# A change to a kernel

A Trainium2 kernel in raw Bass. Each change is traced through the code before it is run; then its result is given, and at the end why.

## The inputs

From the reference program:

~~~python
kernel_name = 'mk_adaln_d1_jaxref_r4_b2df3d'
~~~

The reference program's inputs, by name, type and shape:

~~~text
L0_attn_x: float32 [2, 2048, 256]
L0_attn_Wq: float32 [256, 256]
L0_attn_bq: float32 [256]
L0_attn_Aq: float32 [8, 256]
L0_attn_Bq: float32 [256, 8]
L0_attn_Wk: float32 [256, 256]
L0_attn_bk: float32 [256]
L0_attn_Ak: float32 [8, 256]
L0_attn_Bk: float32 [256, 8]
L0_attn_Wv: float32 [256, 256]
L0_attn_bv: float32 [256]
L0_attn_Av: float32 [8, 256]
L0_attn_Bv: float32 [256, 8]
L0_attn_Wo: float32 [256, 256]
L0_attn_bo: float32 [256]
L0_attn_Ao: float32 [8, 256]
L0_attn_Bo: float32 [256, 8]
L0_ffn_gate_w: float32 [8, 256]
L0_ffn_shared_gate: float32 [512, 256]
L0_ffn_shared_up: float32 [512, 256]
L0_ffn_shared_down: float32 [256, 512]
L0_ffn_r_gate: float32 [8, 512, 256]
L0_ffn_r_up: float32 [8, 512, 256]
L0_ffn_r_down: float32 [8, 256, 512]
L0_c: float32 [2, 256]
L0_wmod: float32 [256, 1536]
~~~

## The kernel

This version passes the check below. Parts that the changes do not touch are left out, as marked.

~~~python
from contextlib import ExitStack
import numpy as np
import concourse.bass as bass
from concourse import mybir
F32 = mybir.dt.float32
BF16 = mybir.dt.bfloat16
U32 = mybir.dt.uint32
ALU = mybir.AluOpType
ACT = mybir.ActivationFunctionType
AX = mybir.AxisListType
P = 128
B, S, D = 2, 2048, 256
H, DH = 16, 16
R = 8
LORA_SCALE = 2.0
F, E = 512, 8
T = B * S
HALF = D // P
FC = F // P
CH = 512
NCH = T // CH
CPB = S // CH
TPC = CH // P
NT = T // P
KT = S // P
NH = B * H
# ... lines 27 to 41 stand in the diff
        eng.wait_ge(semaphore, n)
class Region:
    def __init__(self, nc, start, end):
        self.nc, self.at, self.end = nc, start, end
    def __call__(self, name, shape, dt=F32):
        size = int(np.prod(shape[1:])) * (2 if dt == BF16 else 4)
        t = self.nc.alloc_sbuf_tensor_at(name, shape, dt, offset=self.at)
        self.at += -(-size // 32) * 32
        assert self.at <= self.end, name
        return t
class Steps:
    def __init__(self, eng, sem):
        self.eng, self.sem, self.count, self.loop = eng, sem, 0, None
# ... lines 55 to 58 left out
    def turns(self, index, per):
        self.loop, self.first = index * per, self.count
    def close(self, trips, per):
        assert self.count == self.first + per, (self.count, self.first, per)
        self.count, self.loop = self.first + trips * per, None
def buffers(name, shape, dt, region, n=2):
    return [region(f"{name}{i}", shape, dt) for i in range(n)]
def block_kernel(nc, io, out):
    with ExitStack() as ctx:
        names = {}
        def sem(name):
            names[name] = ctx.enter_context(nc.semaphore(name))
            return names[name]
        ps = ctx.enter_context(nc.psum_tensor("ps", [P, 8, 512], F32))
        def scratch(name, shape, dt=F32):
# ... lines 74 to 83 stand in the diff
        experts_at = top - expert_bytes
        held = Region(nc, -(-nc.sbuf_base // 32) * 32, experts_at)
        ident = held("ident", [P, P])
        before = held("before", [P, P])
        eps = held("eps", [P, 1])
        woT = held("woT", [P, HALF, D])
        gateT = held("gateT", [P, HALF, E])
        rowmod = held("rowmod", [P, B, 4, D])
        gbo = held("gbo", [P, B, D])
        wgT = held("wgT", [P, HALF, F])
# ... lines 94 to 100 stand in the diff
        r = Region(nc, stage_at, experts_at)
        v_all = r("v_all", [P, NT, D])
        qs = buffers("qs", [P, S], BF16, r, NB)
        ks = buffers("ks", [P, S], BF16, r, NB)
# ... lines 105 to 110 stand in the diff
        r = Region(nc, experts_at, top)
        cT = r("cT", [P, HALF, B])
# ... lines 113 to 119 left out
        bqk = r("bqk", [P, 4])
# ... lines 121 to 123 left out
        colmod = r("colmod", [P, 2, HALF, B])
        gtmp = r("gtmp", [P, 3, B, 2, D])
# ... lines 126 to 137 stand in the diff
        rdT = r("rdT", [P, E, FC, D])
        r = Region(nc, stage_at, experts_at)
        h2T = r("h2T", [P, HALF, T])
        after_h2T = r.at
        o_in = buffers("o_in", [P, HALF, CH], F32, r)
        l_in = buffers("l_in", [P, HALF, CH], F32, r)
        x_in = buffers("x_in", [P, TPC, D], F32, r)
# ... lines 145 to 150 stand in the diff
        r = Region(nc, after_h2T, experts_at)
        onehot = r("onehot", [P, NT, E])
        ra = r("ra", [P, NT, E])
        rb = r("rb", [P, NT, E])
        rt = r("rt", [P, NT, E])
        rmax = r("rmax", [P, NT])
        rix = r("rix", [P, NT])
        score = r("score", [P, NT])
        slot = r("slot", [P, NT], U32)
        cmp8 = r("cmp8", [P, E, NT])
        segs = r("segs", [P, 4, E])
# ... lines 162 to 186 stand in the diff
        s_const = sem("s_const")
        s_shared = sem("s_shared")
# ... lines 189 to 194 left out
        s_mod = sem("s_mod")
# ... lines 196 to 198 left out
        s_norm = sem("s_norm")
        s_xn_free = sem("s_xn_free")
# ... lines 201 to 208 stand in the diff
        s_ones = sem("s_ones")
        s_vs = sem("s_vs")
# ... lines 211 to 213 left out
        s_mrows = [sem(f"s_mrows{p}") for p in range(NB)]
        s_score = sem("s_score")
        s_exp_free = sem("s_exp_free")
        s_prob_free = sem("s_prob_free")
        s_head = sem("s_head")
# ... lines 219 to 224 stand in the diff
        s_xb = sem("s_xb")
        s_x1 = sem("s_x1")
# ... lines 227 to 235 left out
        s_lg = sem("s_lg")
        s_oh = sem("s_oh")
# ... lines 238 to 246 stand in the diff
        s_gu_free = sem("s_gu_free")
# ... lines 248 to 253 stand in the diff
        s_egu = sem("s_egu")
        s_esig = sem("s_esig")
# ... lines 256 to 261 left out
        s_cx = [sem(f"s_cx{u}") for u in range(NG)]
        s_cy = [sem(f"s_cy{u}") for u in range(NG)]
        s_out = sem("s_out")
        s_ost = [sem(f"s_ost{u}") for u in range(NG)]
        def hold(eng):
            eng.sem_inc(s_hold, 1)
# ... lines 268 to 274 left out
        rows = lambda dram, t, n: dram[bass.ds(t * P, n * P), :].rearrange("(t p) d -> p t d", p=P)
        def setup_sync(sp):
            for dst, src in const_loads:
                sp.dma_start(dst[:], src).then_inc(s_const, 16)
            for dst, name in ((wgT, "wgT"), (wuT, "wuT"), (wdT, "wdT")):
                sp.dma_start(dst[:], io[name]).then_inc(s_shared, 16)
# ... lines 281 to 303 left out
        def setup_vector(dve, step):
# ... lines 305 to 308 left out
            dve.tensor_copy(cB[:], cS[:].unsqueeze(3).to_broadcast([P, HALF, B, P])).then_inc(s_crow, 1)
# ... lines 310 to 312 left out
            for m in range(4):
                dst = wqkv[:, m] if m < 3 else woT[:]
# ... lines 315 to 328 left out
            dve.tensor_tensor(gbo[:], rowmod[:, :, 0, :], bo_row[:].unsqueeze(1).to_broadcast([P, B, D]), ALU.mult)
            dve.wait_ge(s_mcol, 1)
            step(dve.tensor_copy(colmod[:].rearrange("p v k b -> p (v k b)"), ps[:, 0, 0:2 * HALF * B]))
            dve.tensor_scalar(colmod[:, 1], colmod[:, 1], 1.0, None, ALU.add).then_inc(s_mod, 1)
        def project_sync(sp):
# ... lines 334 to 345 stand in the diff
                for u in range(2):
                    sp.wait_ge(s_norm, 2 * i + u + 1)
                    load(2 * i + u + 2, u)
                    store(2 * i + u, i // 2, (i % 2) * 2 + u)
            for g in range(NCH - 2, NCH):
                store(g, g // CPB, g % CPB)
        def project_tensor(pe):
            pe.sem_inc(s_xn_free, AHEAD)
            pe.sem_inc(s_v, 1)
            def turn(g, u):
                pe.wait_ge(s_norm, g + 1)
                pe.wait_ge(s_hT, g)
                for k in range(HALF):
                    for t in range(TPC):
                        mm = pe.transpose(ps[:, k, t * P:(t + 1) * P], xn[u][:, t, k * P:(k + 1) * P], ident[:])
                mm.then_inc(s_xn_free, 1)
# ... lines 362 to 368 stand in the diff
                    mm.then_inc(s_unit, 1)
                for t in range(TPC):
# ... lines 371 to 375 left out
            pe.wait_ge(s_mod, 1)
            turn(0, 0)
            with pe.Fori(0, NCH // 2 - 1) as i:
                for u in range(2):
                    turn(2 * i + u + 1, 1 - u)
                    proj(2 * i + u, u)
            turn(NCH - 1, 1)
            proj(NCH - 2, 0)
# ... lines 384 to 391 stand in the diff
                act.activation(std[:], mv[:, :, 1], ACT.Sqrt, bias=eps[:, 0:1]).then_inc(s_std, 1)
            def modulate(g, u, b):
                act.wait_ge(s_xn_free, AHEAD + g + 1)
                for k in range(HALF):
                    a = act.activation(hT[u][:, k, :], ps[:, k, :], ACT.Identity,
# ... lines 397 to 409 stand in the diff
            with act.Fori(0, NCH // 2 - 1) as i:
                for u in range(2):
                    root(2 * i + u + 1)
                    act.wait_ge(s_v, 1 + TPC * (2 * i + u))
                    modulate(2 * i + u + 1, 1 - u, (i * 2 + u + 1) // CPB)
                    take(2 * i + u)
            root(NCH - 1)
            act.wait_ge(s_v, 1 + TPC * (NCH - 2))
            modulate(NCH - 1, 1, B - 1)
# ... lines 419 to 425 stand in the diff
                for t in range(TPC):
                    st = dve.bn_stats(stats[:, t, :], x_t[u][:, t, :])
                step(st)
                hold(dve)
# ... lines 430 to 433 left out
                step(dve.reciprocal(std[:], std[:]))
                dve.wait_ge(s_xn_free, g + 1)
                for t in range(TPC):
                    a = dve.tensor_scalar(xn[u][:, t, :], x_t[u][:, t, :], mv[:, t, 0:1], std[:, t:t + 1],
# ... lines 438 to 456 stand in the diff
                    norm(2 * i + u + 1, 1 - u, i + u)
                    cut(2 * i + u)
            step.close(NCH // 2 - 1, per)
# ... lines 460 to 473 stand in the diff
                    for group, part, n in runs:
# ... lines 475 to 479 left out
                        sp.dma_start(tile[group * DH:(group + n) * DH, :],
                                     src[:, bass.ds(num(h) * DH, DH), :]).then_inc(s_stack[p], 16)
# ... lines 482 to 487 left out
            def head_store(h):
                sp.wait_ge(s_head, num(h) + 1)
                sp.dma_start(o_dram[bass.ds(num(h), 1)].squeeze(0), head_out[:]).then_inc(s_hstore, 16)
            def turn(h, last):
                if last >= 2:
                    sp.wait_ge(s_score, 2 * KT * num(h))
                    stack(plus(h, 2))
                head_store(plus(h, -1))
                if last >= 1:
# ... lines 497 to 505 stand in the diff
            with sp.Fori(0, trips) as i:
                for u in range(NB):
                    turn((i, 1 + u), 2)
            for n in range(1 + NB * trips, NH):
                turn((0, n), NH - 1 - n)
            head_store((0, NH - 1))
# ... lines 512 to 518 stand in the diff
                if k == 0:
                    pe.wait_ge(s_stack[p], 96 * (nth(h) + 1))
                if k < RING:
                    pe.wait_ge(s_ring, MAXIMA * num(h))
                else:
                    pe.wait_ge(s_ring, MAXIMA * num(h) + k - RING + 1)
                pe.matmul(ps[:, 4 + k % RING, :], qs[p][0:ROWS, t * P:(t + 1) * P],
                          ks[p][0:ROWS, c * CH:(c + 1) * CH], start=True, stop=True).then_inc(s_max, 1)
            def turn_maxima(h):
                pe.wait_ge(s_neg, num(h) + 1)
                pe.transpose(ps[0:KT, 4 + UNITS % RING, 0:P], mneg[:, :], ident[:]).then_inc(s_max, 1)
            def scores(h, kt, half):
                p = buf(h)
                if kt == 0 and half == 0:
                    pe.wait_ge(s_mrows[p], 32 * (nth(h) + 2))
                pe.wait_ge(s_exp_free, 2 * KT * num(h) + 2 * kt + half + 1)
                for c in range(2):
                    q = (2 * half + c) * CH
                    mm = pe.matmul(ps[:, 2 * half + c, :], ks[p][0:ROWS + 2, kt * P:(kt + 1) * P],
                                   qs[p][0:ROWS + 2, q:q + CH], start=True, stop=True)
                mm.then_inc(s_score, 1)
            def weigh(h, kt):
                if kt == 0:
                    pe.wait_ge(s_vs, num(h) + 1)
                    pe.wait_ge(s_head, num(h))
                pe.wait_ge(s_exp_free, AHEAD + 2 * KT * num(h) + 2 * kt + 2)
                for j in range(CPB):
# ... lines 546 to 576 stand in the diff
                for k in range(UNITS):
                    dve.wait_ge(s_max, MAXIMA * n + k + 1)
                    dve.tensor_reduce(mx[:, k // CPB, k % CPB:k % CPB + 1], ps[:, 4 + k % RING, :], AX.X,
                                      ALU.max).then_inc(s_ring, 1)
                dve.wait_ge(s_ring, MAXIMA * n + UNITS)
                dve.tensor_reduce(mneg[:], mx[:], AX.X, ALU.max, negate=True).then_inc(s_neg, 1)
                dve.wait_ge(s_max, MAXIMA * n + UNITS + 1)
                dve.wait_ge(s_mrows[buf(h)], 32 * (nth(h) + 1))
                turned = ps[0:KT, 4 + UNITS % RING, 0:P]
                step(dve.tensor_copy(mb[buf(h)][:, 0, :], turned))
                dve.tensor_tensor(mb[buf(h)][:, 1, :], turned, mb[buf(h)][:, 0, :],
                                  ALU.subtract).then_inc(s_ring, 1)
            for p in range(NB):
                dve.sem_inc(s_mrows[p], 32)
# ... lines 591 to 597 left out
        def attend_scalar(act):
            act.sem_inc(s_exp_free, AHEAD)
            act.sem_inc(s_hstore, 16)
            def exps(n, kt):
                act.wait_ge(s_prob_free, KT * n + kt + 1)
                for half in range(2):
                    act.wait_ge(s_score, 2 * KT * n + 2 * kt + half + 1)
# ... lines 605 to 607 left out
            def head_copy(n):
                act.wait_ge(s_prob_free, AHEAD + KT * (n + 1))
                act.wait_ge(s_hstore, 16 * (n + 1))
                act.copy(head_out[:], ps[:, 7, :]).then_inc(s_head, 1)
            for kt in range(KT):
                exps(0, kt)
            with act.Fori(1, NH) as n:
                for kt in range(KT):
                    exps(n, kt)
                    if kt == 0:
                        head_copy(n - 1)
            head_copy(NH - 1)
        def attend_gpsimd(pool, step):
            for p in range(NB):
                step(pool.memset(ks[p][ROWS:ROWS + 2, :], 1.0))
                step(pool.memset(vs[p][:], 0.0))
                step(pool.memset(vs[p][:, :, DH:DH + 1], 1.0))
            pool.sem_inc(s_ones, 1)
            pool.wait_ge(s_vbank_free, AHEAD + NT)
            def stage(h):
                n = num(h)
                pool.tensor_copy(vs[buf(h)][:, :, 0:DH],
# ... lines 630 to 654 stand in the diff
                sp.wait_ge(s_x1, g + 1)
                sp.dma_start(rows(x1_dram, g * TPC, TPC), x1[u][:]).then_inc(s_x1st[u], 16)
                sp.wait_ge(s_h2, g + 1)
                sp.dma_start(rows(h2_dram, g * TPC, TPC), h2[u][:]).then_inc(s_h2st[u], 16)
            load(0, 0, 0, 0)
# ... lines 660 to 667 left out
        def merge_tensor(pe):
            pe.sem_inc(s_h2_free, AHEAD)
            pe.wait_ge(s_exp_free, AHEAD + 2 * KT * NH)
            pe.wait_ge(s_ring, MAXIMA * NH)
# ... lines 672 to 679 left out
            def turn(g, u):
                pe.wait_ge(s_h2, g + 1)
                pe.wait_ge(s_h2T, g + 1)
                for k in range(HALF):
                    for t in range(TPC):
                        mm = pe.transpose(ps[:, 2 + k, t * P:(t + 1) * P], h2[u][:, t, k * P:(k + 1) * P], ident[:])
                mm.then_inc(s_h2_free, 1)
                pe.wait_ge(s_h2T, g + 2)
                pe.wait_ge(s_lg, g + 1)
                for t in range(TPC):
                    for k in range(HALF):
                        mm = pe.matmul(ps[:, 4, t * E:(t + 1) * E], h2Tc[u][:, k, t * P:(t + 1) * P],
                                       gateT[:, k, :], start=(k == 0), stop=(k == 1))
                mm.then_inc(s_lgp, 1)
            out_proj(0, 0)
            with pe.Fori(0, NCH // 2 - 1) as i:
                for u in range(2):
                    out_proj(2 * i + u + 1, 1 - u)
                    turn(2 * i + u, u)
            out_proj(NCH - 1, 1)
            turn(NCH - 2, 0)
            turn(NCH - 1, 1)
# ... lines 702 to 708 stand in the diff
                dve.wait_ge(s_x1st[u], 16 * (nth + 1))
                step(dve.tensor_tensor(x1[u][:], ps[:, 0:2, :].rearrange("p c (t d) -> p (c t) d", d=D),
                                       rowmod[:, bass.ds(b, 1), 0, :].to_broadcast([P, TPC, D]), ALU.mult))
# ... lines 712 to 724 left out
                dve.wait_ge(s_h2st[u], 16 * (nth + 1))
                for t in range(TPC):
                    a = dve.tensor_scalar(h2[u][:, t, :], x1[u][:, t, :], mv2[:, t, 0:1], std2[:, t:t + 1],
                                          ALU.subtract, ALU.mult)
                a.then_inc(s_n2, 1)
# ... lines 730 to 737 stand in the diff
                    divide(2 * i + u + 1, 1 - u, i + u)
                    residual(2 * i + u, u, i, i // 2)
            step.close(NCH // 2 - 1, per)
# ... lines 741 to 743 left out
        def merge_gpsimd(pool, step):
            def bias(g, u, nth, b):
                pool.wait_ge(s_oin[u], 80 * (nth + 1))
# ... lines 747 to 767 left out
        def merge_scalar(act):
            act.sem_inc(s_h2T, 1)
            act.sem_inc(s_lg, 1)
            with act.Fori(0, NCH // 2) as i:
                for u in range(2):
                    g = 2 * i + u
                    act.wait_ge(s_var2, g + 1)
                    act.activation(std2[:], mv2[:, :, 1], ACT.Sqrt, bias=eps[:, 0:1]).then_inc(s_std2, 1)
                    act.wait_ge(s_h2_free, AHEAD + g + 1)
# ... lines 777 to 781 left out
                    act.copy(logits[:, bass.ds(TPC * g, TPC), :].rearrange("p t e -> p (t e)"),
                             ps[:, 4, 0:TPC * E]).then_inc(s_lg, 1)
        def route_vector(dve, step):
# ... lines 785 to 807 left out
            need, p, q, at = (segs[:, k, :] for k in range(4))
# ... lines 809 to 825 left out
            dve.tensor_scalar(tile_e[:], tile_f[:], float(E - 1), None, ALU.min).then_inc(s_route, 1)
# ... lines 827 to 831 left out
        def route_scalar(act):
            act.wait_ge(s_oh, 1)
            act.activation(score[:], rmax[:], ACT.Sigmoid).then_inc(s_sig, 1)
        def shared_sync(sp):
            sp.wait_ge(s_route, 1)
            for u in range(2):
                sp.wait_ge(s_h2st[u], 16 * (NCH // 2 + 1))
# ... lines 839 to 889 stand in the diff
            pe.wait_ge(s_lg, NCH + 1)
            def gate_up(g):
                for fc in range(FC):
                    pe.wait_ge(s_gu_free, FC * g + fc + 1)
                    for w, bank in ((wgT, 2 + 2 * (fc % 2)), (wuT, 3 + 2 * (fc % 2))):
# ... lines 895 to 898 left out
            def down(g, u):
                pe.wait_ge(s_gu_free, AHEAD + FC * (g + 1))
                pe.wait_ge(s_x2, g + 1)
# ... lines 902 to 922 left out
        def shared_vector(dve, step):
            def hidden(g, u):
                for fc in range(FC):
                    dve.wait_ge(s_silu, FC * g + fc + 1)
                    if fc == 0:
                        wait(dve, s_y, g - 1)
                    dve.tensor_tensor(hid[u][:, fc, :], sgate[fc % 2][:], ps[:, 3 + 2 * (fc % 2), :],
                                      ALU.mult).then_inc(s_gu_free, 1)
            def residual(g, u, nth, b):
# ... lines 932 to 934 left out
                dve.wait_ge(s_xr[u], 16 * (nth + 1))
                dve.tensor_tensor(xr[u][:], xr[u][:], ymod[:], ALU.add).then_inc(s_x2, 1)
                dve.wait_ge(s_x2, g + 2)
            dve.sem_inc(s_x2, 1)
# ... lines 939 to 945 left out
            step.close(NCH // 2 - 1, 2)
            residual(NCH - 2, 0, NCH // 2 - 1, B - 1)
# ... lines 948 to 955 stand in the diff
                sp.dma_start(xs[u][:], xs_dram[bass.ds(k * P, P), :]).then_inc(s_xs[u], 16)
            def store(k, u):
                sp.wait_ge(s_eout, k + 2)
                sp.dma_start(ys_dram[bass.ds(k * P, P), :], eout[u][:]).then_inc(s_est[u], 16)
            load(0, 0)
            load(1, 1)
            load(2, 0)
            with sp.Fori(0, LAST // 2) as i:
                for u in range(2):
                    load(2 * i + u + 3, 1 - u)
                    store(2 * i + u, u)
            for k in range(LAST, NTILE):
                store(k, k % 2)
# ... lines 969 to 977 stand in the diff
                mm.then_inc(s_xs_free, 1)
            def gate_up(k, u):
                e = pe.value_load(tile_e[0:1, bass.ds(k, 1)], min_val=0, max_val=E - 1)
                pe.wait_ge(s_xsT, k + 1)
                wait(pe, s_ehid, k)
# ... lines 983 to 994 left out
            def down(k, u):
                e = pe.value_load(tile_e[0:1, bass.ds(k, 1)], min_val=0, max_val=E - 1)
                pe.wait_ge(s_ehT, k + 2)
                pe.wait_ge(s_eout, k + 1)
                for c in range(FC):
# ... lines 1000 to 1020 stand in the diff
                act.wait_ge(s_egu, k + 1)
                wait(act, s_ehid, k)
                act.activation(esig[u][:], ps[:, 1 + 2 * u, :], ACT.Silu).then_inc(s_esig, 1)
            def take(k, u):
                act.wait_ge(s_ehTp, k + 1)
                wait(act, s_ey, k - 1)
                act.copy(ehT[u][:].rearrange("p c n -> p (c n)"), ps[:, 5, :]).then_inc(s_ehT, 1)
            act.sem_inc(s_ehT, 1)
# ... lines 1029 to 1037 left out
            for k in range(LAST, NTILE):
                if k + 1 < NTILE:
                    silu(k + 1, (k + 1) % 2)
                take(k, k % 2)
        def routed_vector(dve):
# ... lines 1043 to 1048 stand in the diff
                dve.tensor_copy(xsT[u][:].rearrange("p c n -> p (c n)"), ps[:, 0, 0:D]).then_inc(s_xsT, 1)
            def hidden(k, u):
                dve.wait_ge(s_esig, k + 1)
                wait(dve, s_ehTp, k - 1)
                dve.tensor_tensor(ehid[u][:], esig[u][:], ps[:, 2 + 2 * u, :], ALU.mult).then_inc(s_ehid, 1)
            def take(k, u, nth):
# ... lines 1055 to 1073 stand in the diff
                    hidden(k + 1, (k + 1) % 2)
                if k + 2 < NTILE:
                    rows_in(k + 2, k % 2)
                take(k, k % 2, k // 2)
        def combine_sync(sp):
            for u in range(2):
                sp.wait_ge(s_x2st[u], 16 * NCH // 2)
            def load(i, u):
                sp.dma_start(cx[u][:], x2_dram[bass.ds((NG * i + u) * P, P), :]).then_inc(s_cx[u], 16)
            def store(i, u):
                sp.wait_ge(s_out, NG + NG * i + u + 1)
                sp.dma_start(out[bass.ds((NG * i + u) * P, P), :], cx[u][:]).then_inc(s_ost[u], 16)
# ... lines 1086 to 1095 left out
            for u in range(NG):
                sp.wait_ge(s_ost[u], 16 * (NT // NG))
                sp.wait_ge(s_est[u % 2], 16 * ((NTILE + 1 - u % 2) // 2))
        def combine_gpsimd(pool, step):
            for u in range(2):
                pool.wait_ge(s_est[u], 16 * ((NTILE + 1 - u) // 2))
            with pool.Fori(0, NT // NG) as i:
                step.turns(i, NG)
                for u in range(NG):
                    pool.wait_ge(s_out, NG * i + u + 1)
                    step(pool.tensor_copy(cix[u][:], slot[:, bass.ds(NG * i + u, 1)]))
                    hold(pool)
                    pool.indirect_dma_start(cy[u][:], None, ys_dram,
                                            bass.IndirectOffsetOnAxis(cix[u][:, 0:1], 0)).then_inc(s_cy[u], 16)
            step.close(NT // NG, NG)
        def combine_vector(dve, step):
            dve.sem_inc(s_out, NG)
            with dve.Fori(0, NT // NG) as i:
                step.turns(i, NG)
                for u in range(NG):
# ... lines 1116 to 1119 left out
                    dve.tensor_tensor(cx[u][:], cx[u][:], cy[u][:], ALU.add).then_inc(s_out, 1)
            step.close(NT // NG, NG)
        @block.sync
        def _(sp):
# ... lines 1124 to 1131 left out
        def _(pe):
# ... lines 1133 to 1140 left out
        def _(act):
# ... lines 1142 to 1149 left out
        def _(dve):
# ... lines 1151 to 1157 left out
            routed_vector(dve)
            combine_vector(dve, step)
# ... lines 1160 to 1165 stand in the diff
            combine_gpsimd(pool, step)
def laid_out(a):
# ... lines 1168 to 1172 left out
    at = lambda n: a["L0_attn_" + n]
# ... lines 1174 to 1195 left out
def kernel(**inputs):
# ... lines 1197 to 1199 left out
    arrays, io = {}, {}
    for name, a in laid_out({k: np.asarray(v) for k, v in inputs.items()}).items():
        a = np.ascontiguousarray(a)
        arrays["in_" + name] = a
        io[name] = nc.dram_tensor("in_" + name, a.shape, mybir.dt.from_np(a.dtype), kind="ExternalInput").ap()
# ... lines 1205 to 1208 left out
~~~

## The check

Each version is built for the chip and then run in the instruction-level simulator with its race detector on. The run must end, and the outputs must be finite and agree with the reference within bounds. A version can fail by a data race, a semaphore race, a deadlock, NaN or inf, wrong values, a read of memory that it has not written, or a refusal by the build. The simulator fills memory that was never written with NaN and refuses most reads of bytes that still belong to an earlier tile.

## Change 1, to the kernel above

~~~diff
--- before.py
+++ after.py
@@ -27,15 +27,19 @@
 ROWS = 6 * DH
 NTILE = NT + E - 1
 NSLOT = NTILE * P
+ZERO = 3
 EPS = 1e-5
 AHEAD = 2
 Q_RUNS = ((0, 0, 3), (3, 0, 2), (5, 0, 1))
 K_RUNS = ((0, 0, 3), (3, 1, 2), (5, 2, 1))
-MAX_UNITS = [5] * 8 + [4] * 6 + [0] * 2
 UNITS = KT * CPB
+LEAD = 4 * CPB
+UQ = 2 * D // P
+XW = D + 1
 MAXIMA = UNITS + 1
 RING = 3
-NG = 4
+NSC = 4
+NG = 8
 NB = 3
 def wait(eng, semaphore, n):
     if not isinstance(n, int) or n > 0:
@@ -74,10 +78,11 @@
             return nc.dram_tensor(name, shape, dt, kind="Internal").ap()
         qk_dram = scratch("qk_parts", (2, 3, B * D, S), BF16)
         o_dram = scratch("head_out", (NH, P, CH))
+        rl_dram = scratch("inverse_sums", (NH * CPB, CH))
         h2_dram = scratch("h2_rows", (T, D))
         x1_dram = scratch("x1_rows", (T, D))
         x2_dram = scratch("x2_rows", (T, D))
-        xs_dram = scratch("sorted_in", (NSLOT, D))
+        xs_dram = scratch("sorted_in", (NSLOT, XW))
         ys_dram = scratch("sorted_out", (NSLOT, D))
         top = nc.sbuf_usable_end // 32 * 32
         expert_bytes = E * 4 * (2 * HALF * F + FC * D)
@@ -94,7 +99,7 @@
         wuT = held("wuT", [P, HALF, F])
         wdT = held("wdT", [P, FC, D])
         ones = held("ones", [P, P])
-        zero_row = held("zero_row", [P, D])
+        zero_row = held("zero_row", [P, XW])
         logits = held("logits", [P, NT, E])
         iotas = held("iotas", [P, E + NT + 40])
         stage_at = held.at
@@ -105,6 +110,7 @@
         vs = buffers("vs", [P, KT, 32], F32, r, NB)
         mb = buffers("mb", [KT, 2, P], BF16, r, NB)
         head_out = r("head_out_sb", [P, CH])
+        prob_at = r.at
         prob = r("prob", [P, 2, S])
         mx = r("mx", [P, KT, CPB])
         mneg = r("mneg", [P, KT])
@@ -126,12 +132,12 @@
         x_t = buffers("x_t", [P, TPC, D], F32, r)
         xn = buffers("xn", [P, TPC, D], F32, r)
         hT = buffers("hT", [P, HALF, CH], F32, r)
-        qf = buffers("qf", [P, CH], F32, r)
-        rest = buffers("rest", [P, CH], F32, r)
-        parts = buffers("parts", [P, 3, CH], BF16, r)
+        qf = buffers("qf", [P, CH], F32, r, UQ)
+        parts = buffers("parts", [P, 3, CH], BF16, r, UQ)
         stats = r("stats", [P, TPC, 6])
         mv = r("mv", [P, TPC, 2])
         std = r("std", [P, TPC])
+        rest = buffers("rest", [P, CH], F32, Region(nc, prob_at, experts_at), UQ)
         r = Region(nc, experts_at, top)
         rgT = r("rgT", [P, E, HALF, F])
         ruT = r("ruT", [P, E, HALF, F])
@@ -145,6 +151,7 @@
         x1 = buffers("x1", [P, TPC, D], F32, r)
         h2 = buffers("h2", [P, TPC, D], F32, r)
         h2Tc = buffers("h2Tc", [P, HALF, CH], F32, r)
+        sums = r("sums", [P, CH])
         stats2 = r("stats2", [P, TPC, 6])
         mv2 = r("mv2", [P, TPC, 2])
         std2 = r("std2", [P, TPC])
@@ -162,25 +169,25 @@
         tcmp = r("tcmp", [P, 40, E])
         tile_f = r("tile_f", [P, 40])
         tile_e = r("tile_e", [P, 40], U32)
-        sc_x = buffers("sc_x", [P, D], F32, r)
-        sc_in = buffers("sc_in", [P, D], F32, r)
-        sc_ix = buffers("sc_ix", [P, 1], U32, r)
-        sc_s = buffers("sc_s", [P, 1], F32, r)
+        sc_x = buffers("sc_x", [P, XW], F32, r, NSC)
+        sc_ix = buffers("sc_ix", [P, 1], U32, r, NSC)
         route_end = r.at
         sgate = buffers("sgate", [P, CH], F32, r)
         hid = buffers("hid", [P, FC, CH], F32, r)
         ymod = r("ymod", [P, TPC, D])
         xr = buffers("xr", [P, TPC, D], F32, r)
         r = Region(nc, stage_at, experts_at)
-        xs = buffers("xs", [P, D], F32, r)
+        xs = buffers("xs", [P, XW], F32, r)
         xsT = buffers("xsT", [P, HALF, P], F32, r)
         esig = buffers("esig", [P, F], F32, r)
         ehid = buffers("ehid", [P, F], F32, r)
         ehT = buffers("ehT", [P, FC, P], F32, r)
         eout = buffers("eout", [P, D], F32, r)
-        cy = buffers("cy", [P, D], F32, r, NG)
         cx = buffers("cx", [P, D], F32, r, NG)
         cix = buffers("cix", [P, 1], U32, r, NG)
+        assert r.at <= after_h2T
+        r = Region(nc, experts_at, top)
+        cy = buffers("cy", [P, D], F32, r, NG)
         block = ctx.enter_context(nc.Block())
         s_chain = {e: sem(f"chain_{e}") for e in ("dve", "act", "pool")}
         s_hold = sem("s_hold")
@@ -201,8 +208,9 @@
         s_hT = sem("s_hT")
         s_unit = sem("s_unit")
         s_qbank_free = sem("s_qbank_free")
+        s_rest = sem("s_rest")
         s_qf_free = sem("s_qf_free")
-        s_parts = [sem(f"s_parts{u}") for u in range(2)]
+        s_parts = [sem(f"s_parts{o}") for o in range(UQ)]
         s_v = sem("s_v")
         s_vbank_free = sem("s_vbank_free")
         s_stack = [sem(f"s_stack{p}") for p in range(NB)]
@@ -219,6 +227,9 @@
         s_hstore = sem("s_hstore")
         s_expert = sem("s_expert")
         s_zero = sem("s_zero")
+        s_sums = sem("s_sums")
+        s_rl = sem("s_rl")
+        s_rlst = sem("s_rlst")
         s_oin = [sem(f"s_oin{u}") for u in range(2)]
         s_on = sem("s_on")
         s_op = sem("s_op")
@@ -238,9 +249,8 @@
         s_rank = sem("s_rank")
         s_route = sem("s_route")
         s_sig = sem("s_sig")
-        s_scx = [sem(f"s_scx{u}") for u in range(2)]
-        s_scx_free = sem("s_scx_free")
-        s_scat = [sem(f"s_scat{u}") for u in range(2)]
+        s_scx = [sem(f"s_scx{u}") for u in range(NSC)]
+        s_scat = [sem(f"s_scat{u}") for u in range(NSC)]
         s_xr = [sem(f"s_xr{u}") for u in range(2)]
         s_gu = sem("s_gu")
         s_silu = sem("s_silu")
@@ -248,6 +258,7 @@
         s_y = sem("s_y")
         s_x2 = sem("s_x2")
         s_x2st = [sem(f"s_x2st{u}") for u in range(2)]
+        s_xsc = sem("s_xsc")
         s_xs = [sem(f"s_xs{u}") for u in range(2)]
         s_xs_free = sem("s_xs_free")
         s_xsT = sem("s_xsT")
@@ -334,12 +345,12 @@
             def load(g, u):
                 sp.dma_start(x_t[u][:], rows(io["x"], g * TPC, TPC)).then_inc(s_x[u], 16)
             def store(g, b, j):
-                for o in range(4):
-                    u = o % 2
-                    sp.wait_ge(s_qf_free, AHEAD + 4 * g + o + 1)
+                for o in range(UQ):
+                    half = o % 2
+                    sp.wait_ge(s_qf_free, UQ + UQ * g + o + 1)
                     dst = qk_dram[o // 2].rearrange("s (b c) t -> c s b t", b=B)
-                    sp.dma_start(dst[u * P:(u + 1) * P, :, bass.ds(b, 1), bass.ds(j * CH, CH)].squeeze(2),
-                                 parts[u][:]).then_inc(s_parts[u], 16)
+                    sp.dma_start(dst[half * P:(half + 1) * P, :, bass.ds(b, 1), bass.ds(j * CH, CH)].squeeze(2),
+                                 parts[o][:]).then_inc(s_parts[o], 16)
             load(0, 0)
             load(1, 1)
             with sp.Fori(0, NCH // 2 - 1) as i:
@@ -362,7 +373,7 @@
             def proj(g, u):
                 pe.wait_ge(s_hT, g + 1)
                 for o in range(4):
-                    pe.wait_ge(s_qbank_free, 4 * g + o + 1)
+                    pe.wait_ge(s_qbank_free, UQ * g + o + 1)
                     for k in range(HALF):
                         mm = pe.matmul(ps[:, 2 + o % 2, :], wqkv[:, o // 2, k, (o % 2) * P:(o % 2 + 1) * P],
                                        hT[u][:, k, :], start=(k == 0), stop=(k == 1))
@@ -384,8 +395,8 @@
             proj(NCH - 1, 1)
         def project_scalar(act):
             act.sem_inc(s_qbank_free, AHEAD)
-            for u in range(2):
-                act.sem_inc(s_parts[u], 16)
+            for o in range(UQ):
+                act.sem_inc(s_parts[o], 16)
             act.wait_ge(s_mod, 1)
             def root(g):
                 act.wait_ge(s_var, g + 1)
@@ -397,13 +408,13 @@
                                        bias=colmod[:, 0, k, bass.ds(b, 1)], scale=colmod[:, 1, k, bass.ds(b, 1)])
                 a.then_inc(s_hT, 1)
             def take(g):
-                for o in range(4):
-                    u, scale = o % 2, 0.25 if o < 2 else 1.0
-                    act.wait_ge(s_unit, 4 * g + o + 1)
-                    act.wait_ge(s_qf_free, 4 * g + o + 1)
-                    act.activation(qf[u][:], ps[:, 2 + u, :], ACT.Identity, bias=bqk[:, o:o + 1], scale=scale)
-                    act.wait_ge(s_parts[u], 16 * (2 * g + o // 2 + 1))
-                    act.activation(parts[u][:, 0, :], ps[:, 2 + u, :], ACT.Identity, bias=bqk[:, o:o + 1],
+                for o in range(UQ):
+                    bank, scale = 2 + o % 2, 0.25 if o < 2 else 1.0
+                    act.wait_ge(s_unit, UQ * g + o + 1)
+                    act.wait_ge(s_qf_free, UQ * g + o + 1)
+                    act.activation(qf[o][:], ps[:, bank, :], ACT.Identity, bias=bqk[:, o:o + 1], scale=scale)
+                    act.wait_ge(s_parts[o], 16 * (g + 1))
+                    act.activation(parts[o][:, 0, :], ps[:, bank, :], ACT.Identity, bias=bqk[:, o:o + 1],
                                    scale=scale).then_inc(s_qbank_free, 1)
             root(0)
             modulate(0, 0, 0)
@@ -419,7 +430,7 @@
             take(NCH - 2)
             take(NCH - 1)
         def project_vector(dve, step):
-            dve.sem_inc(s_qf_free, AHEAD)
+            dve.sem_inc(s_qf_free, UQ)
             dve.sem_inc(s_vbank_free, AHEAD)
             def norm(g, u, nth):
                 dve.wait_ge(s_x[u], 16 * (nth + 1))
@@ -438,19 +449,17 @@
                                           ALU.subtract, ALU.mult)
                 a.then_inc(s_norm, 1)
             def cut(g):
-                for o in range(4):
-                    u = o % 2
-                    dve.wait_ge(s_qbank_free, AHEAD + 4 * g + o + 1)
-                    step(dve.tensor_tensor(rest[u][:], qf[u][:], parts[u][:, 0, :], ALU.subtract))
-                    step(dve.tensor_copy(parts[u][:, 1, :], rest[u][:]))
-                    dve.tensor_tensor(parts[u][:, 2, :], rest[u][:], parts[u][:, 1, :],
+                for o in range(UQ):
+                    dve.wait_ge(s_rest, UQ * g + o + 1)
+                    step(dve.tensor_copy(parts[o][:, 1, :], rest[o][:]))
+                    dve.tensor_tensor(parts[o][:, 2, :], rest[o][:], parts[o][:, 1, :],
                                       ALU.subtract).then_inc(s_qf_free, 1)
                 for t in range(TPC):
                     dve.wait_ge(s_v, 1 + TPC * g + t + 1)
                     dve.tensor_tensor(v_all[:, bass.ds(TPC * g + t, 1), :].squeeze(1), ps[:, 4 + t % 2, 0:D],
                                       bv_row[:], ALU.add).then_inc(s_vbank_free, 1)
             norm(0, 0, 0)
-            per = 2 * (2 + 8)
+            per = 2 * (2 + UQ)
             with dve.Fori(0, NCH // 2 - 1) as i:
                 step.turns(i, per)
                 for u in range(2):
@@ -460,14 +469,19 @@
             norm(NCH - 1, 1, NCH // 2 - 1)
             cut(NCH - 2)
             cut(NCH - 1)
+        def project_gpsimd(pool):
+            with pool.Fori(0, NCH) as g:
+                for o in range(UQ):
+                    pool.wait_ge(s_qbank_free, AHEAD + UQ * g + o + 1)
+                    pool.tensor_tensor(rest[o][:], qf[o][:], parts[o][:, 0, :], ALU.subtract).then_inc(s_rest, 1)
         num = lambda h: NB * h[0] + h[1]
         nth = lambda h: h[0] + h[1] // NB
         buf = lambda h: h[1] % NB
         plus = lambda h, k: (h[0], h[1] + k)
         half_bank = lambda h: slice(2 * h, 2 * h + 2)
         def attend_sync(sp):
-            for u in range(2):
-                sp.wait_ge(s_parts[u], 16 * (2 * NCH + 1))
+            for o in range(UQ):
+                sp.wait_ge(s_parts[o], 16 * (NCH + 1))
             def stack(h):
                 p = buf(h)
                 for which, runs, tile in ((0, Q_RUNS, qs[p]), (1, K_RUNS, ks[p])):
@@ -497,9 +511,6 @@
                     maxima(plus(h, 1))
             for n in range(NB):
                 stack((0, n))
-            sp.wait_ge(s_mod, 1)
-            sp.dma_start(xs_dram.rearrange("(n p) d -> p n d", p=P),
-                         zero_row[:].unsqueeze(1).to_broadcast([P, NTILE, D])).then_inc(s_zero, 16)
             maxima((0, 0))
             maxima((0, 1))
             trips = (NH - 5) // NB
@@ -512,7 +523,7 @@
         def attend_tensor(pe):
             pe.sem_inc(s_prob_free, AHEAD)
             pe.wait_ge(s_ones, 1)
-            pe.wait_ge(s_qbank_free, AHEAD + 4 * NCH)
+            pe.wait_ge(s_qbank_free, AHEAD + UQ * NCH)
             pe.wait_ge(s_vbank_free, AHEAD + NT)
             def unit(h, k):
                 p, t, c = buf(h), k // CPB, k % CPB
@@ -546,31 +557,41 @@
                     mm = pe.matmul(ps[32 * j:32 * j + 32, 7, :], vs[buf(h)][:, kt, :],
                                    prob[:, kt % 2, j * CH:(j + 1) * CH], start=(kt == 0), stop=(kt == KT - 1))
                 mm.then_inc(s_prob_free, 1)
-            def turn(h, first=False, last=False):
-                k = 0
-                for kt in range(KT):
-                    n = 0 if last else MAX_UNITS[kt]
-                    scores(h, kt, 0)
-                    for _ in range(n // 2):
-                        unit(plus(h, 1), k)
-                        k += 1
-                    scores(h, kt, 1)
-                    for _ in range(n - n // 2):
-                        unit(plus(h, 1), k)
-                        k += 1
-                    if kt or not first:
-                        weigh(*((h, kt - 1) if kt else (plus(h, -1), KT - 1)))
-                    if kt == KT - 2 and not last:
+            def turn(h, after):
+                for kt in range(1, KT + 1 if after else KT):
+                    s = (h, kt) if kt < KT else (plus(h, 1), 0)
+                    first, who = LEAD + CPB * (kt - 1), plus(h, 1)
+                    turns = first == UNITS and after >= 1
+                    if first >= UNITS:
+                        first, who = first - UNITS, plus(h, 2)
+                    units = [(who, first + c) for c in range(CPB)] if after >= (1 if who == plus(h, 1) else 2) else []
+                    scores(*s, 0)
+                    if not turns:
+                        for k in units[:2]:
+                            unit(*k)
+                    scores(*s, 1)
+                    if not turns:
+                        for k in units[2:]:
+                            unit(*k)
+                    weigh(h, kt - 1)
+                    if turns:
                         turn_maxima(plus(h, 1))
+                        for k in units:
+                            unit(*k)
+                if not after:
+                    weigh(h, KT - 1)
             for k in range(UNITS):
                 unit((0, 0), k)
             turn_maxima((0, 0))
-            turn((0, 0), first=True)
+            for k in range(LEAD):
+                unit((0, 1), k)
+            for half in range(2):
+                scores((0, 0), 0, half)
             with pe.Fori(0, (NH - 2) // NB) as i:
                 for u in range(NB):
-                    turn((i, 1 + u))
-            turn((0, NH - 1), last=True)
-            weigh((0, NH - 1), KT - 1)
+                    turn((i, u), 2)
+            turn((0, NH - 2), 1)
+            turn((0, NH - 1), 0)
         def attend_vector(dve, step):
             def head(h):
                 n = num(h)
@@ -630,25 +651,36 @@
                                  v_all[:, bass.ds(n // H * KT, KT), bass.ds(n % H * DH, DH)]).then_inc(s_vs, 1)
             for n in range(NB):
                 stage((0, n))
-            for u in range(2):
-                pool.wait_ge(s_parts[u], 16 * (2 * NCH + 1))
-            for dst, name in ((rgT, "rgT"), (ruT, "ruT"), (rdT, "rdT")):
-                pool.dma_start(dst[:], io[name]).then_inc(s_expert, 16)
-            with pool.Fori(0, NH // NB - 1) as i:
+            for o in range(UQ):
+                pool.wait_ge(s_parts[o], 16 * (NCH + 1))
+            padded = xs_dram.rearrange("(n p) d -> p n d", p=P)
+            def zero(piece):
+                pool.dma_start(padded[:, bass.ds(piece * ZERO, ZERO), :],
+                               zero_row[:].unsqueeze(1).to_broadcast([P, ZERO, XW])).then_inc(s_zero, 16)
+            with pool.Fori(0, E) as i:
                 for u in range(NB):
                     pool.wait_ge(s_prob_free, AHEAD + KT * (NB * i + u + 1))
                     stage((i, NB + u))
-            for n in range(NH // NB * NB, NH):
+                    dst, name = ((rgT, "rgT"), (ruT, "ruT"), (rdT, "rdT"))[u]
+                    pool.dma_start(dst[:, bass.ds(i, 1)], io[name][:, bass.ds(i, 1)]).then_inc(s_expert, 16)
+                zero(i)
+            for n in range(NB * (E + 1), NH):
                 pool.wait_ge(s_prob_free, AHEAD + KT * (n - NB + 1))
                 stage((0, n))
+                zero(n - NB * (E + 1) + E)
         def merge_sync(sp):
             sp.wait_ge(s_hstore, 16 * (NH + 1))
+            sp.dma_start(sums[:], o_dram.rearrange("n (j r) t -> (n j) r t", r=32)[:, DH, :]).then_inc(s_sums, 16)
+            sp.wait_ge(s_rl, 1)
+            sp.dma_start(rl_dram, sums[:]).then_inc(s_rlst, 16)
+            sp.wait_ge(s_rlst, 16)
             def load(g, u, b, j):
                 for k in range(HALF):
                     heads = o_dram[bass.ds(b * H + k * (H // HALF), H // HALF)]
                     rows_of = heads[:, bass.ds(32 * j, 32), :]
                     sp.dma_start(o_in[u][:, k, :], rows_of[:, 0:DH, :]).then_inc(s_oin[u], 16)
-                    sp.dma_start(l_in[u][:, k, :], rows_of[:, DH:DH + 1, :].to_broadcast(
+                    inv = rl_dram.rearrange("(n j) t -> n j t", j=CPB)[bass.ds(b * H + k * (H // HALF), H // HALF)]
+                    sp.dma_start(l_in[u][:, k, :], inv[:, bass.ds(j, 1), :].to_broadcast(
                         [H // HALF, DH, CH])).then_inc(s_oin[u], 16)
                 sp.dma_start(x_in[u][:], rows(io["x"], g * TPC, TPC)).then_inc(s_oin[u], 16)
             def store(g, u):
@@ -702,7 +734,6 @@
         def merge_vector(dve, step):
             def divide(g, u, nth):
                 dve.wait_ge(s_oin[u], 80 * (nth + 1))
-                step(dve.reciprocal(l_in[u][:], l_in[u][:]))
                 dve.tensor_tensor(o_in[u][:], o_in[u][:], l_in[u][:], ALU.mult).then_inc(s_on, 1)
             def residual(g, u, nth, b):
                 dve.wait_ge(s_op, g + 1)
@@ -730,8 +761,10 @@
             for u in range(2):
                 dve.sem_inc(s_x1st[u], 16)
                 dve.sem_inc(s_h2st[u], 16)
+            dve.wait_ge(s_sums, 16)
+            dve.reciprocal(sums[:], sums[:]).then_inc(s_rl, 1)
             divide(0, 0, 0)
-            per = 2 * 4
+            per = 2 * 3
             with dve.Fori(0, NCH // 2 - 1) as i:
                 step.turns(i, per)
                 for u in range(2):
@@ -839,51 +872,44 @@
                 sp.wait_ge(s_x1st[u], 16 * (NCH // 2 + 1))
             def load(g, u):
                 sp.dma_start(xr[u][:], rows(x1_dram, g * TPC, TPC)).then_inc(s_xr[u], 16)
-            def token_rows(t, u):
-                sp.wait_ge(s_scx_free, t + 1)
-                sp.dma_start(sc_x[u][:], h2_dram[bass.ds(t * P, P), :]).then_inc(s_scx[u], 16)
+            def token_rows(i, u):
+                wait(sp, s_scat[u], 16 * i)
+                sp.dma_start(sc_x[u][:, 0:D], h2_dram[bass.ds((NSC * i + u) * P, P), :]).then_inc(s_scx[u], 16)
+            for u in range(NSC):
+                token_rows(0, u)
             load(0, 0)
             load(1, 1)
-            with sp.Fori(0, NT // 2) as i:
-                for u in range(2):
-                    token_rows(2 * i + u, u)
-            with sp.Fori(0, NCH // 2 - 1) as i:
-                for u in range(2):
-                    g = 2 * i + u
-                    sp.wait_ge(s_x2, g + 2)
-                    sp.dma_start(rows(x2_dram, g * TPC, TPC), xr[u][:]).then_inc(s_x2st[u], 16)
-                    sp.wait_ge(s_x2st[u], 16 * (i + 1))
-                    load(g + 2, u)
-            for u in range(2):
-                g = NCH - 2 + u
+            def store(g, u):
                 sp.wait_ge(s_x2, g + 2)
                 sp.dma_start(rows(x2_dram, g * TPC, TPC), xr[u][:]).then_inc(s_x2st[u], 16)
+            with sp.Fori(0, NCH // 2 - 1) as i:
+                for u in range(2):
+                    for v in range(NSC):
+                        token_rows(2 * i + u + 1, v)
+                    store(2 * i + u, u)
+                    sp.wait_ge(s_x2st[u], 16 * (i + 1))
+                    load(2 * i + u + 2, u)
+            for v in range(NSC):
+                token_rows(NCH - 1, v)
+            for u in range(2):
+                store(NCH - 2 + u, u)
         def scatter_gpsimd(pool, step):
-            pool.sem_inc(s_scx_free, AHEAD)
             pool.wait_ge(s_route, 1)
             pool.wait_ge(s_sig, 1)
-            pool.wait_ge(s_zero, 16)
+            pool.wait_ge(s_zero, 16 * NTILE // ZERO)
             def scatter(i, u):
-                t = 2 * i + u
                 pool.wait_ge(s_scx[u], 16 * (i + 1))
-                wait(pool, s_scat[u], 16 * i)
                 hold(pool)
-                pool.tensor_copy(sc_ix[u][:], slot[:, bass.ds(t, 1)])
-                step(pool.tensor_copy(sc_s[u][:], score[:, bass.ds(t, 1)]))
+                pool.tensor_copy(sc_ix[u][:], slot[:, bass.ds(NSC * i + u, 1)])
+                step(pool.tensor_copy(sc_x[u][:, D:XW], score[:, bass.ds(NSC * i + u, 1)]))
                 hold(pool)
-                pool.tensor_scalar(sc_in[u][:], sc_x[u][:], sc_s[u][:, 0:1], None,
-                                   ALU.mult).then_inc(s_scx_free, 1)
-                pool.wait_ge(s_scx_free, AHEAD + t + 1)
-                hold(pool)
-                pool.indirect_dma_start(xs_dram, bass.IndirectOffsetOnAxis(sc_ix[u][:, 0:1], 0), sc_in[u][:],
+                pool.indirect_dma_start(xs_dram, bass.IndirectOffsetOnAxis(sc_ix[u][:, 0:1], 0), sc_x[u][:],
                                         None).then_inc(s_scat[u], 16)
-            for u in range(2):
-                scatter(0, u)
-            with pool.Fori(1, NT // 2) as i:
-                step.turns(i - 1, 2)
-                for u in range(2):
+            with pool.Fori(0, NT // NSC) as i:
+                step.turns(i, NSC)
+                for u in range(NSC):
                     scatter(i, u)
-            step.close(NT // 2 - 1, 2)
+            step.close(NT // NSC, NSC)
         def shared_tensor(pe):
             pe.wait_ge(s_shared, 48)
             pe.sem_inc(s_gu_free, AHEAD)
@@ -948,8 +974,8 @@
             residual(NCH - 1, 1, NCH // 2 - 1, B - 1)
         LAST = NTILE - 3
         def routed_sync(sp):
-            for u in range(2):
-                sp.wait_ge(s_scat[u], 16 * (NT // 2))
+            for u in range(NSC):
+                sp.wait_ge(s_scat[u], 16 * (NT // NSC))
             sp.wait_ge(s_y, NCH)
             def load(k, u):
                 sp.wait_ge(s_xs_free, k + 1)
@@ -969,9 +995,9 @@
         def routed_tensor(pe):
             pe.sem_inc(s_xs_free, AHEAD)
             pe.wait_ge(s_x2, NCH + 1)
-            pe.wait_ge(s_expert, 48)
-            def turn_in(k, u, nth):
-                pe.wait_ge(s_xs[u], 16 * (nth + 1))
+            pe.wait_ge(s_expert, 48 * E)
+            def turn_in(k, u):
+                pe.wait_ge(s_xsc, k + 1)
                 pe.wait_ge(s_xsT, k)
                 for c in range(HALF):
                     mm = pe.transpose(ps[:, 0, c * P:(c + 1) * P], xs[u][:, c * P:(c + 1) * P], ident[:])
@@ -1000,21 +1026,21 @@
                     mm = pe.matmul(ps[:, 6, 0:D], ehT[u][:, c, :], rdT[:, bass.ds(e, 1), c, :].squeeze(1),
                                    start=(c == 0), stop=(c == FC - 1))
                 mm.then_inc(s_ey, 1)
-            turn_in(0, 0, 0)
+            turn_in(0, 0)
             gate_up(0, 0)
-            turn_in(1, 1, 0)
+            turn_in(1, 1)
             with pe.Fori(0, LAST // 2) as i:
                 for u in range(2):
                     gate_up(2 * i + u + 1, 1 - u)
                     turn_hidden(2 * i + u, u)
-                    turn_in(2 * i + u + 2, u, i + 1)
+                    turn_in(2 * i + u + 2, u)
                     down(2 * i + u, u)
             for k in range(LAST, NTILE):
                 if k + 1 < NTILE:
                     gate_up(k + 1, (k + 1) % 2)
                 turn_hidden(k, k % 2)
                 if k + 2 < NTILE:
-                    turn_in(k + 2, k % 2, (k + 2) // 2)
+                    turn_in(k + 2, k % 2)
                 down(k, k % 2)
         def routed_scalar(act):
             def silu(k, u):
@@ -1043,6 +1069,9 @@
             dve.wait_ge(s_x2, NCH + 1)
             dve.sem_inc(s_ehid, 1)
             dve.sem_inc(s_eout, 1)
+            def weigh_rows(k, u, nth):
+                dve.wait_ge(s_xs[u], 16 * (nth + 1))
+                dve.tensor_scalar(xs[u][:, 0:D], xs[u][:, 0:D], xs[u][:, D:XW], None, ALU.mult).then_inc(s_xsc, 1)
             def rows_in(k, u):
                 dve.wait_ge(s_xs_free, AHEAD + k + 1)
                 wait(dve, s_egu, k - 1)
@@ -1055,19 +1084,25 @@
                 dve.wait_ge(s_ey, k + 1)
                 dve.wait_ge(s_est[u], 16 * nth)
                 dve.tensor_copy(eout[u][:], ps[:, 6, 0:D]).then_inc(s_eout, 1)
+            weigh_rows(0, 0, 0)
+            weigh_rows(1, 1, 0)
             rows_in(0, 0)
             rows_in(1, 1)
+            weigh_rows(2, 0, 1)
             hidden(0, 0)
             hidden(1, 1)
             rows_in(2, 0)
+            weigh_rows(3, 1, 1)
             take(0, 0, 0)
             hidden(2, 0)
             rows_in(3, 1)
+            weigh_rows(4, 0, 2)
             take(1, 1, 0)
             with dve.Fori(1, LAST // 2) as i:
                 for u in range(2):
                     hidden(2 * i + u + 1, 1 - u)
                     rows_in(2 * i + u + 2, u)
+                    weigh_rows(2 * i + u + 3, 1 - u, i + 1 + u)
                     take(2 * i + u, u, i)
             for k in range(LAST, NTILE):
                 if k + 1 < NTILE:
@@ -1160,6 +1195,7 @@
         @block.gpsimd
         def _(pool):
             step = Steps(pool, s_chain["pool"])
+            project_gpsimd(pool)
             attend_gpsimd(pool, step)
             merge_gpsimd(pool, step)
             scatter_gpsimd(pool, step)
~~~

### Trace

1. The hunks in order.
- Constants: ZERO=3, LEAD=16, UQ=4, XW=257, NSC=4, NG 4 to 8; MAX_UNITS removed.
- DRAM: new `rl_dram` (128×512); `xs_dram` 257 wide. `zero_row` 257 wide.
- SBUF: `prob_at`; `qf`, `parts`, `rest` four deep, `rest` placed on `prob`; new `sums`; `sc_x` four deep and 257 wide; `xs` 257 wide; `cy` moved to `experts_at`.
- Semaphores: new `s_rest`, `s_sums`, `s_rl`, `s_rlst`, `s_xsc`; four each of `s_parts`, `s_scx`, `s_scat`.
- Projection: store/take/cut indexed by o; the first subtract moves to `project_gpsimd`.
- `attend_sync`: zero DMA and `s_mod` wait removed.
- `attend_tensor`: units, scores, weigh re-interleaved; banks 0-7.
- `attend_gpsimd`: expert loads and zeroing in pieces.
- Merge: one reciprocal of `sums`, sent through `rl_dram`.
- Shared/scatter: token loads interleaved with x2 stores; score carried in column D.
- Routed: `weigh_rows` on VectorE; `s_expert` 48·E.

2. Projection counts. `s_qf_free` starts at 4; take(g,o) waits 4g+o+1, met by cut(g-1,o), which follows Pool's subtract (`s_rest`), so `qf[o]` is free. Store waits `UQ + UQ*g + o + 1`, the increment of cut(g,o). `s_parts[o]` ends at 16·9, equal to `16 * (NCH + 1)`. Steps per loop trip: 2·(2+4)=12, against the old 2·(2+8) with two steps per o: consistent. Pool rewrites `rest[o]` at g after `s_qbank_free` from take(g,o), itself after cut(g-1,o). The Pool operands are all SBUF, so legal.

3. Does `rest` collide with `prob`? It covers 8192 bytes of `prob`'s 16384. `exps` writes `prob` after `s_score`; scores follow the units' `s_stack` waits; stack follows `sp.wait_ge(s_parts[o], 16 * (NCH + 1))`, after the last cut. That chain orders the reuse.

4. Space in the expert region for projection: `qf` grows 4096 bytes, `parts` 6144, `rest` leaves 4096; the region is 8·4·(2048+1024)=98304 bytes. Lines 113-123 hide the rest of the total. The routed region: xs 2·1056, xsT 2048, esig 4096, ehid 4096, ehT 4096, eout 2048, cx 8192, cix 256 = 26944 ≤ 32768, so the `after_h2T` assert holds.

5. TensorE schedule. turn(h): kt=1 gives first=16; kt=12 gives 60..63; kt=13 gives first=64=UNITS, so turn_maxima(h+1), then units 0-3 of h+2; kt=16 gives 12..15. All 64 units are covered in ring order. With after=1, head 32 gets no units; with after=0, kt ends at 15, then weigh(15). weigh(h,0) waits `s_head >= h`; head_copy(h-1) follows exps(h,0) and needs weigh(h-1,15), issued at kt=16 of the previous turn after scores(h,0): satisfiable.

6. Does the earlier use of head h+2 deadlock with the SP stack? SP turn(n) waits `s_score >= 32n`, stacks n+2, stores head n-1. SP reaches turn(n) after maxima(n) in turn(n-1) (and the prologue), produced at kt=13 of PE turn(n-1). PE needs stack(n+2) at kt=13 of turn(n). `s_score=32n` arrives at kt=15 of turn(n-1). No cycle. Buffer (n+2)%3 belongs to head n-1, whose units and scores completed before that count; matmuls complete in program order, as the Trainium skill's "PSUM — Partial Sum Buffer" states. scores(h+1,0) needs SP's maxima(h+1), behind head_store(h-1), available from kt=1. The body of `maxima` is left out.

7. Zero and expert counts. Pieces 0-7 come from the loop; n=27..31 gives pieces 8-12; 13·3=39=NTILE. The wait `16 * NTILE // ZERO`=208=13·16. `s_expert` totals 24·16=384=48·8. Stages: 0-2, 3-26, 27-31. The writer of `zero_row` is left out; the diff changes no memset, which fits a whole-tile memset. Pool's DMAs follow `s_rest`-phase waits that descend from `s_mod`.

8. `sums`: row DH of each 32-row group, (n j)=128 rows, the row the old broadcast read. It lies past 12288·… the o_in/l_in/x_in/x1/h2/h2Tc block: 32768+49152=81920 from `stage_at`, inside old `prob`/`mx` bytes or beyond; the load follows `s_hstore >= 16·33`, after the last weigh. The chain `s_sums`, `s_rl`, `s_rlst` precedes every `load`. `per` drops 8 to 6 with one step removed per divide.

9. Scatter. `token_rows(i,u)` waits `s_scat[u] >= 16i`; Pool writes `sc_ix[u]` and `sc_x[u][:, D:XW]` after `s_scx[u] >= 16(i+1)`, so after the previous scatter completed. i runs 0, 1..6, 7. The step waits for the second copy and with it for the `sc_ix` copy before it on the same queue, and the descriptor generator reads it after that wait. SP's store waits can delay Pool but do not deadlock it. `s_x2st[u]` still reaches 64.

10. `weigh_rows` at the start: k=0,1 need only loads. weigh_rows(2) waits `s_xs[0] >= 32`; load(2) needs `s_xs_free >= 3`, turn_in(0). weigh_rows(3) needs load(3) (i=0,u=0, `s_xs_free >= 4`, turn_in(1)). weigh_rows(4) needs load(4), issued after store(0), which waits `s_eout >= 2`; take(0) precedes it on VectorE. In the loop, weigh_rows(k+3) needs load(k+3), behind store(k-1); take(k-1) is earlier. nth: i=1,u=0: k=5, nth 2=5//2; u=1: k=6, nth 3.

11. Last trip. LAST=36; i ends at 17, u=1: weigh_rows(38, 0, 19). `s_xsc` reaches 39, and turn_in(38) waits 39. `s_xs[0]` gets 20 loads, 320=16·20. Load into `xs[u]` waits for the transposes, which waited `s_xsc`. Closed.

12. Who orders `cy` against the expert weights? `cy` occupies the first 8192 bytes of `rgT`, read by gate_up matmuls. Gathers follow `pool.wait_ge(s_est[u], ...)` at 320 and 304, all 39 stores, after take(38), down(38) and every gate_up before it. Earlier `cT` and friends were long overwritten. `cx` loads on SP follow the routed stores in issue only, but `cx` has its own bytes over dead `h2T`, ordered by `s_y`. NT//NG=4 trips; lines 1086-1095 are left out.

13. Semaphore arithmetic on `s_xs[u]` now waited by VectorE: load(k+2) on u cannot issue before turn_in(k), which needs weigh_rows(k), so one DMA is in flight per semaphore. `s_zero` and `s_expert` are waited only at their full totals. Padded rows give 0·0.

14. Weighing. Every count balances and every reused buffer has a closing wait. The riskiest new access is `stack(plus(h, 2))` against the earlier units of head h+2, closed by `sp.wait_ge(s_score, 2 * KT * num(h))` and `pe.wait_ge(s_stack[p], 96 * (nth(h) + 1))`; next is `rest` on `prob`, closed through `s_parts`. Residual risk lies in the unseen `zero_row` fill and in space. The forecast is a pass.

Verdict before the run: it passes the check (chance of passing: 62 in 100).

### Result

The version failed with a data race.

~~~text
RaceCondition: Serialization hazard (Pool instruction with Q7 core 6 writing SBUF partitions 96-111 then Pool instruction with Q7 core 0 writing SBUF partitions 96-111): the earlier instruction is Pool instruction #44 and engine Pool is only synchronized with Pool instructions through #39 when the current instruction issues; two Q7 cores both reading, or both writing, the same 16 SBUF partitions at the same time can corrupt data and hang the Pool engine (seen on trn2 hardware). Make the Pool engine wait for the earlier instruction's completion before it issues the current one.
Earlier instruction:
I-6936 :  PL TensorTensor wait:S[s_qbank_free]>=R[Pool_tmp_6933] out=[dt.float32@rest3_114_set:[[512, 128], [1, 512]]] in=[dt.float32@qf3_103_set:[[512, 128], [1, 512]], dt.bfloat16@parts3_107_set:[[1536, 128], [1, 512]]] op=AluOpType.subtract  update:S[s_rest]++1
Current instruction:
I-6939 :  PL Memset out=[dt.bfloat16@ks0_67_set+196608:[[2048, 2], [1, 2048]]] mode=Const constant=16256  update:S[chain_pool]++1
~~~

## Trying a fix

The earlier instruction, Pool #44, is `rest[3] = qf[3] - parts[3]` on 128 partitions; there Q7 core 6 writes partitions 96-111. The current one is the memset of `ks[0][ROWS:ROWS + 2, :]`. `ROWS` is 96 and cores are counted from the operand's start partition, so core 0 writes in that same group. The new call `project_gpsimd(pool)` puts the subtracts before these memsets. The last one increments `s_rest`, but only VectorE waits on it; Pool runs on, known complete only through #39. A repair can make Pool wait for all UQ * NCH = 32 increments before the first memset. Program order is no barrier between cores, and later waits such as `s_vbank_free` come too late. The end of `project_gpsimd` covers every later user. Subtracts among themselves keep one core per group, and the memsets carry `step`.

~~~diff
--- before.py
+++ after.py
@@ -475,4 +475,5 @@
                     pool.wait_ge(s_qbank_free, AHEAD + UQ * g + o + 1)
                     pool.tensor_tensor(rest[o][:], qf[o][:], parts[o][:, 0, :], ALU.subtract).then_inc(s_rest, 1)
+            pool.wait_ge(s_rest, UQ * NCH)
         num = lambda h: NB * h[0] + h[1]
         nth = lambda h: h[0] + h[1] // NB
~~~

The wait at 32 is reached only when all 32 subtracts have completed, so core 6 is idle on partitions 96-111 when the memset issues. No other increment goes to `s_rest`, and Pool waits on its own finished work, so no cycle arises and no space is used. The risk is a second fault hidden behind this early stop: the attention interleave, the pieces of zeroing, the scatter or the routed weighing have not yet run to the end. Chance of passing: 77 in 100.

The patched version passed the check.

The run confirms that a Pool wait on `s_rest` at 32 removes the reported race and that no second fault shows in the simulator; the patched version was not run on a chip. The patch cures the fault. It gives up the overlap of the last subtracts with the first memset, and leaves the rest of the change in place. The same wait before the first memset in `attend_gpsimd` would order the same pair. That the memsets are ordered among themselves rests on the body of `Steps`, whose lines 55 to 58 are left out; the passing run agrees with it.

## Why change 1 failed

The deciding rule comes from the message: two Q7 cores must not both write, or both read, the same 16 partitions at once, even in different tensors. The Trainium skill's "GPSIMD Engine Reference" says that consecutive Pool instructions are no barrier between cores. In the passing kernel the memset had no Pool instruction before it. On trn2 such an overlap has been seen to corrupt data and hang the engine; whether the two meet depends on timing.

The trace in hindsight. No step visited the seam on the Pool queue between `project_gpsimd` and `attend_gpsimd`. Step 1 left out the hunk that adds the `project_gpsimd(pool)` call. Step 2 closed the new subtract with "The Pool operands are all SBUF, so legal", after checking only cross-engine waits on `rest`, `qf` and `parts`. Step 14's "every reused buffer has a closing wait" tested bytes only, while this hazard concerns partitions and cores.

Step 8 contains a broken figure, "12288·…"; its total of 81920 is right, and `sums` spans 81920 to 83968 from `stage_at`, over the tail of `prob`, `mx` and `mneg`. The sums and counts in steps 2, 4, 7, 11 and 12 recount correctly. The trace named no second fault, and the patched version showed none.

To carry over. When a change adds Pool instructions in front of an existing Pool phase, compare the partition ranges of the new instructions not yet known to be complete with those of the old ones that follow. Count the cores from each operand's start partition. If two different cores would both write, or both read, the same 16 partitions, as with a 128-partition operand and one that starts at 96, look for a wait that implies the earlier one's completion, even when the tensors differ.
